# A change to a kernel

A Trainium2 kernel in raw Bass. Each change is traced through the code before it is run; then its result is given, and at the end why.

## The inputs

From the reference program:

~~~python
kernel_name = 'mk_dlrm_tower_d1_rec_r8_5f7763'
~~~

The reference program's inputs, by name, type and shape:

~~~text
r_dense: float32 [512, 128]
ids: int32 [512, 26]
tbl_0: float32 [125000, 128]
tbl_1: float32 [12500, 128]
tbl_2: float32 [1000, 128]
tbl_3: float32 [12500, 128]
tbl_4: float32 [1000, 128]
tbl_5: float32 [12500, 128]
tbl_6: float32 [12500, 128]
tbl_7: float32 [12500, 128]
tbl_8: float32 [1000, 128]
tbl_9: float32 [1000, 128]
tbl_10: float32 [12500, 128]
tbl_11: float32 [12500, 128]
tbl_12: float32 [12500, 128]
tbl_13: float32 [12500, 128]
tbl_14: float32 [1000, 128]
tbl_15: float32 [1000, 128]
tbl_16: float32 [1250, 128]
tbl_17: float32 [1250, 128]
tbl_18: float32 [1250, 128]
tbl_19: float32 [1000, 128]
tbl_20: float32 [1000, 128]
tbl_21: float32 [1250, 128]
tbl_22: float32 [1000, 128]
tbl_23: float32 [1000, 128]
tbl_24: float32 [1000, 128]
tbl_25: float32 [1000, 128]
W_top1: float32 [479, 512]
b_top1: float32 [512]
W_top2: float32 [512, 256]
b_top2: float32 [256]
W_top3: float32 [256, 1]
~~~

## The kernel

This version passes the check below.

~~~python
import concourse.bass as bass
from concourse import mybir
from contextlib import ExitStack
BATCH = 512
TABLES = 26
DIM = 128
VECTORS = TABLES + 1
HIDDEN1, HIDDEN2 = 512, 256
PAIRS = VECTORS * (VECTORS - 1) // 2
TILE = 128
TILES = BATCH // TILE
LAST = TILES - 1
QUADS = 4
QUAD = 32
GROUPS = TILE // QUADS
HALF = GROUPS // 2
SLABS = 3
FOLDED = SLABS * QUADS
K1 = SLABS + 1
CHUNKS1, CHUNKS2 = HIDDEN1 // 128, HIDDEN2 // 128
ROWS = [125000, 12500, 1000, 12500, 1000, 12500, 12500, 12500, 1000, 1000, 12500, 12500, 12500, 12500,
        1000, 1000, 1250, 1250, 1250, 1000, 1000, 1250, 1000, 1000, 1000, 1000]
LOOKUPS = 12
LOOK_GROUPS = [(0, 1), (2, 3), (4, 5), (6, 7), (8, 9), (10, 11)]
NGROUPS = len(LOOK_GROUPS)
LATE = list(LOOK_GROUPS[-1])
LOOKED_UP = [f for f in range(TABLES) if ROWS[f] == min(ROWS)][:LOOKUPS]
GATHERED = [f for f in range(TABLES) if f not in LOOKED_UP]
NG = len(GATHERED)
assert [i for g in LOOK_GROUPS for i in g] == list(range(LOOKUPS))
WARM_UP = 34
CHUNKS = 8
HALF_TABLE = CHUNKS // 2
PIECE = 2
TABLE_PARTS = min(ROWS) // CHUNKS
LOADED_PARTS = 128
PADDING = (LOADED_PARTS - TABLE_PARTS) * CHUNKS
ONEHOT_RING = 10
TABLE_RING = 3
ROW_TILES = 2
SET = 4
FIRST_TABLES = GATHERED + [LOOKED_UP[i] for i in LATE]
LOOK_COLUMN = [12, 13, 14, 1, 2, 3, 4, 5, 6, 7, 10, 11]
SET_COLUMN = [15, 19, 23, 8]
TWICE = [0, 12, 1, 2, 14]
GRAM_ROWS = list(range(VECTORS)) + TWICE
assert len(GRAM_ROWS) == QUAD
ORDER = [0] * VECTORS
for i, column in enumerate(LOOK_COLUMN):
    ORDER[column] = LOOKED_UP[i] + 1
for g, f in enumerate(GATHERED):
    ORDER[SET_COLUMN[g // SET] + g % SET] = f + 1
assert sorted(ORDER) == list(range(VECTORS))
CHOICES = [(VECTORS - FOLDED, FOLDED), (0, FOLDED), (FOLDED, VECTORS - 2 * FOLDED)]
LEFT_OUT = [(QUAD - 1, c) for c in range(QUADS - 1, FOLDED, QUADS)]
def assign_pairs():
    cells = {}
    for r, n in enumerate(GRAM_ROWS):
        for k, (first, width) in enumerate(CHOICES):
            for c in range(width):
                if first + c != n and (r, c) not in LEFT_OUT:
                    cells.setdefault((min(n, first + c), max(n, first + c)), []).append((r, c, k))
    taken = {}
    def give(pair, seen):
        for r, c, k in cells[pair]:
            if (r, c) not in seen:
                seen.add((r, c))
                if (r, c) not in taken or give(taken[r, c][0], seen):
                    taken[r, c] = (pair, k)
                    return True
        return False
    for pair in sorted(cells):
        assert give(pair, set())
    assert len(taken) == PAIRS
    return taken
def tile_tables(t):
    return FIRST_TABLES if t == 0 else GATHERED
def tile_set(t, k):
    n = len(tile_tables(t))
    return list(range(SET * k, min(SET * k + SET, n)))
NSETS = -(-NG // SET)
assert NSETS == -(-len(FIRST_TABLES) // SET)
W1_SPACING, W1_FROM, W2_FROM = 2, CHUNKS * 3 + 4, CHUNKS * 4 + 6
PLACES = 2
def tables_before(g):
    return sum(len(members) for members in LOOK_GROUPS[:g])
def high_pieces(g, c=CHUNKS):
    return -(-c // PIECE) if g == 0 else CHUNKS // PIECE + g
def low_pieces(g, c=CHUNKS):
    return CHUNKS // PIECE * g + -(-c // PIECE)
def place(i):
    return (i // 2) % 2, i % 2
def first_sample(g):
    return TILE if g == NGROUPS - 1 else 0
def turned_item(t, k):
    return 1 + t * NSETS + k
KEPT_TILE0 = tables_before(NGROUPS - 2) + 2
KEPT_TILE1 = KEPT_TILE0 + 4
KEPT_ALL = KEPT_TILE1 + 2
def slab_rows(s):
    return QUAD - 1 if s == QUADS - 1 else QUAD
def build(nc, dense, ids, lookup_ids, row_ids, tables, stacked, w1, w2, b2, w3, choose, y):
    fp32, fp32r, i32 = mybir.dt.float32, mybir.dt.float32r, mybir.dt.int32
    ALU = mybir.AluOpType
    ACT = mybir.ActivationFunctionType
    with ExitStack() as ctx:
        def sb(name, shape, dt=fp32):
            return ctx.enter_context(nc.sbuf_tensor(name, shape, dt))
        def ps(name, shape):
            return ctx.enter_context(nc.psum_tensor(name, shape, fp32))
        def sem(name):
            return ctx.enter_context(nc.semaphore(name))
        identity = sb("identity", [128, 128])
        ids_all = sb("ids_all", [TILE, len(LATE) + TILES * NG], i32)
        dense_rows = sb("dense_rows", [TILE, TILES, DIM])
        row_ids_sb = sb("row_ids_sb", [TABLE_PARTS, CHUNKS])
        table_sb = [sb(f"table_sb{i}", [LOADED_PARTS, 2, CHUNKS, DIM]) for i in range(TABLE_RING)]
        ids_sb = [sb(f"ids_sb{i}", [LOADED_PARTS, 2, BATCH], i32) for i in range(2)]
        high = [sb(f"high{i}", [TABLE_PARTS, 2, CHUNKS, DIM], fp32r) for i in range(2)]
        low = [sb(f"low{i}", [TABLE_PARTS, 2, CHUNKS, DIM], fp32r) for i in range(2)]
        onehot = sb("onehot", [TABLE_PARTS, ONEHOT_RING, 2, BATCH], fp32r)
        rows = sb("rows", [TILE, ROW_TILES, len(FIRST_TABLES), DIM])
        dense_t = sb("dense_t", [DIM, BATCH])
        vectors = sb("vectors", [DIM, BATCH, QUAD])
        pairs = [sb(f"pairs{i}", [128, SLABS, TILE]) for i in range(2)]
        choose_sb = sb("choose_sb", [128, 2 * FOLDED], i32)
        w1_sb = sb("w1_sb", [128, K1, HIDDEN1])
        w2_sb = sb("w2_sb", [128, CHUNKS1, HIDDEN2])
        b2_sb = sb("b2_sb", [128, CHUNKS2])
        w3_sb = sb("w3_sb", [128, CHUNKS2])
        assert FOLDED * GROUPS <= CHUNKS1 * DIM and TILE == DIM
        h1 = [table_sb[0][:, i, 0:CHUNKS1, :] for i in range(2)]
        h2 = table_sb[0][:, 0, CHUNKS1:CHUNKS1 + CHUNKS2, :]
        y_sb = table_sb[0][0:1, 1, CHUNKS1:2 * CHUNKS1, :].rearrange("p c d -> p (c d)")
        folded = [table_sb[1][:, i, 0:CHUNKS1, :].rearrange("p c d -> p (c d)")[:, 0:FOLDED * GROUPS]
                  .rearrange("p (c g) -> p c g", g=GROUPS) for i in range(2)]
        turned = [ps(f"turned{i}", [DIM, SET, TILE]) for i in range(2)]
        gram = ps("gram", [128, 2, HALF, 32])
        kept_ps = [ps(f"kept_ps{i}", [DIM, BATCH]) for i in range(4)]
        assert place(LOOKUPS - 1) == (1, 1)
        h1_ps = [kept_ps[0], kept_ps[1]]
        y_ps = kept_ps[2]
        h2_ps = kept_ps[3]
        layer1_last_ps = [turned[0][:, 0, :], turned[1][:, 0, :], h1_ps[1][:, 0:TILE], h1_ps[0][:, 0:TILE]]
        y_last_ps = gram[:, 1].rearrange("p g c -> p (g c)")[0:1, 0:TILE]
        layer2_last_ps = [gram[:, 0].rearrange("p g c -> p (g c)")[:, 0:TILE], h2_ps[:, 0:TILE]]
        s_ids = sem("s_ids")
        s_dense = sem("s_dense")
        s_mask = sem("s_mask")
        s_w1 = sem("s_w1")
        s_w2 = sem("s_w2")
        s_b2 = sem("s_b2")
        s_w3 = sem("s_w3")
        s_out = sem("s_out")
        s_gathered = [[sem(f"s_gathered{t}_{k}") for k in range(NSETS)] for t in range(TILES)]
        s_identity = sem("s_identity")
        s_pairs_init = sem("s_pairs_init")
        s_row_ids = sem("s_row_ids")
        s_first_tables = [sem(f"s_first_tables{h}") for h in range(2)]
        s_table = [sem(f"s_table{p}") for p in range(NGROUPS)]
        s_lookup_ids = [sem(f"s_lookup_ids{p}") for p in range(NGROUPS)]
        s_high = sem("s_high")
        s_low = sem("s_low")
        s_onehot = sem("s_onehot")
        s_onehot_read = sem("s_onehot_read")
        s_kept_act = sem("s_kept_act")
        s_turned = sem("s_turned")
        s_vec = sem("s_vec")
        s_gram = sem("s_gram")
        s_chosen = sem("s_chosen")
        s_folded = sem("s_folded")
        s_pairs_act = sem("s_pairs_act")
        s_pairs_dve = sem("s_pairs_dve")
        s_h1_ps = sem("s_h1_ps")
        s_h1 = sem("s_h1")
        s_h2_ps = sem("s_h2_ps")
        s_h2 = sem("s_h2")
        s_y_ps = sem("s_y_ps")
        s_y = sem("s_y")
        block = ctx.enter_context(nc.Block())
        def broadcast_ids(g):
            members = LOOK_GROUPS[g]
            a, n = members[0], len(members)
            slot, at = place(a)
            return ids_sb[slot][:, at:at + n, :], lookup_ids[a:a + n, :].partition_broadcast(LOADED_PARTS)
        def table_place(g):
            a, n = LOOK_GROUPS[g][0], len(LOOK_GROUPS[g])
            return table_sb[(a // 2) % TABLE_RING][0:TABLE_PARTS, a % 2:a % 2 + n]
        def high_place(g):
            a, n = LOOK_GROUPS[g][0], len(LOOK_GROUPS[g])
            return high[place(a)[0]][:, a % 2:a % 2 + n]
        def low_place(g):
            a, n = LOOK_GROUPS[g][0], len(LOOK_GROUPS[g])
            return low[place(a)[0]][:, a % 2:a % 2 + n]
        def bank(i):
            return kept_ps[2 * place(i)[0] + place(i)[1]]
        @block.sync
        def _(sp):
            def load_ids(g):
                if g >= PLACES:
                    sp.wait_ge(s_onehot, CHUNKS * (g - 1))
                to, source = broadcast_ids(g)
                sp.dma_start(to, source).then_inc(s_lookup_ids[g], 16)
            def load_tables(g):
                if g >= TABLE_RING:
                    sp.wait_ge(s_low, low_pieces(g - 3))
                for i in LOOK_GROUPS[g]:
                    r = i * min(ROWS)
                    sp.dma_start(table_sb[(i // 2) % TABLE_RING][:, i % 2],
                                 stacked[r:r + LOADED_PARTS * CHUNKS, :].rearrange("(p c) d -> p c d", c=CHUNKS))\
                      .then_inc(s_table[g], 16)
            def load_first_half_tables(h):
                a, b = h * HALF_TABLE, h * HALF_TABLE + HALF_TABLE
                for i in LOOK_GROUPS[0]:
                    r = i * min(ROWS)
                    sp.dma_start(table_sb[0][:, i, a:b],
                                 stacked[r:r + LOADED_PARTS * CHUNKS, :].rearrange("(p c) d -> p c d", c=CHUNKS)[:, a:b])\
                      .then_inc(s_first_tables[h], 16)
            sp.dma_start(ids_all[:], ids).then_inc(s_ids, 16)
            load_first_half_tables(0)
            load_first_half_tables(1)
            load_ids(1)
            load_tables(1)
            sp.dma_start(dense_rows[:], dense.rearrange("(j p) d -> p j d", p=TILE)).then_inc(s_dense, 16)
            for g in range(2, NGROUPS):
                load_tables(g)
                load_ids(g)
            sp.dma_start(choose_sb[:], choose).then_inc(s_mask, 16)
            for k in range(K1):
                sp.wait_ge(s_onehot_read, W1_FROM + W1_SPACING * k)
                sp.dma_start(w1_sb[:, k, :], w1[:, k, :]).then_inc(s_w1, 16)
            sp.wait_ge(s_onehot_read, W2_FROM)
            sp.dma_start(w2_sb[:], w2.rearrange("(k p) n -> p k n", p=128)).then_inc(s_w2, 16)
            sp.dma_start(b2_sb[:], b2).then_inc(s_b2, 16)
            sp.dma_start(w3_sb[:], w3).then_inc(s_w3, 16)
            sp.wait_ge(s_y, 2)
            sp.dma_start(y.rearrange("b o -> o b"), y_sb[:]).then_inc(s_out, 16)
            sp.wait_ge(s_out, 16)
        @block.gpsimd
        def _(pool):
            pool.memset(identity[:], 0.0).then_inc(s_identity, 1)
            pool.wait_ge(s_identity, 1)
            pool.affine_select(out=identity[:], in_=identity[:], compare_op=ALU.not_equal, fill=1.0, base=0,
                               pattern=[[-1, 128]], channel_multiplier=1).then_inc(s_identity, 1)
            pool.wait_ge(s_ids, 16)
            for t in range(TILES):
                first_id = 0 if t == 0 else len(LATE) + t * NG
                for k in range(NSETS):
                    if t >= ROW_TILES:
                        pool.wait_ge(s_turned, turned_item(t - ROW_TILES, k) + 1)
                    for g in tile_set(t, k):
                        pool.indirect_dma_start(rows[:, t % ROW_TILES, g, :], None, tables[tile_tables(t)[g]],
                                                bass.IndirectOffsetOnAxis(ids_all[:, first_id + g:first_id + g + 1], 0))\
                            .then_inc(s_gathered[t][k], 16)
        @block.tensor
        def _(pe):
            def turn_dense():
                pe.wait_ge(s_dense, 16)
                for j in range(TILES):
                    last = pe.transpose(turned[0][:, j, :], dense_rows[:, j, :], identity[:])
                last.then_inc(s_turned, 1)
            def turn(t, k):
                n = turned_item(t, k)
                pe.wait_ge(s_gathered[t][k], 16 * len(tile_set(t, k)))
                if n >= 2:
                    pe.wait_ge(s_vec, n - 1)
                for i, g in enumerate(tile_set(t, k)):
                    last = pe.transpose(turned[n % 2][:, i, :], rows[:, t % ROW_TILES, g, :], identity[:])
                last.then_inc(s_turned, 1)
            def look_ready(g):
                if g >= PLACES:
                    pe.wait_ge(s_kept_act, tables_before(g - 1))
                if g > 0:
                    pe.wait_ge(s_high, high_pieces(g))
            def look_high(g, c):
                n, first = CHUNKS * g + c, first_sample(g)
                if g == 0 and c % PIECE == 0:
                    pe.wait_ge(s_high, high_pieces(g, c + 1))
                pe.wait_ge(s_onehot, n + 1)
                for j, i in enumerate(LOOK_GROUPS[g]):
                    slot, at = place(i)
                    pe.matmul(bank(i)[:, first:], high[slot][:, at, c, :], onehot[:, n % ONEHOT_RING, j, first:],
                              start=(c == 0), stop=False)
            def look_low(g, c):
                n, first = CHUNKS * g + c, first_sample(g)
                pe.wait_ge(s_low, low_pieces(g, c + 1))
                for j, i in enumerate(LOOK_GROUPS[g]):
                    slot, at = place(i)
                    last = pe.matmul(bank(i)[:, first:], low[slot][:, at, c, :], onehot[:, n % ONEHOT_RING, j, first:],
                                     start=False, stop=(c == CHUNKS - 1))
                last.then_inc(s_onehot_read, 1)
            def look(g, a, b):
                if a == 0:
                    look_ready(g)
                for c in range(a, b):
                    look_high(g, c)
                    look_low(g, c)
            def gram_half(t, h):
                if h == 0:
                    pe.wait_ge(s_vec, turned_item(t, NSETS - 1) + 1)
                if t >= 1:
                    pe.wait_ge(s_folded, 2 * t + (h - 1))
                for g in range(HALF):
                    for q in range(QUADS):
                        v = vectors[:, t * TILE + q * GROUPS + h * HALF + g, :]
                        last = pe.matmul(gram[q * QUAD:q * QUAD + QUAD, h, g, 0:VECTORS], v, v[:, 0:VECTORS],
                                         start=True, stop=True)
                last.then_inc(s_gram, 1)
            def layer1_out(t, c):
                return layer1_last_ps[c] if t == LAST else h1_ps[t % 2][:, c * TILE:c * TILE + TILE]
            def layer1_dense(t):
                if t >= 2:
                    pe.wait_ge(s_h1, t - 1)
                for c in range(CHUNKS1):
                    pe.matmul(layer1_out(t, c), w1_sb[:, SLABS, c * 128:c * 128 + 128],
                              dense_t[:, t * TILE:t * TILE + TILE], start=(c == 0), stop=False)
            def layer1_dense_last(a, b):
                pe.wait_ge(s_h1, LAST if b == CHUNKS1 else LAST - 1)
                for c in range(a, b):
                    pe.matmul(layer1_out(LAST, c), w1_sb[:, SLABS, c * 128:c * 128 + 128],
                              dense_t[:, LAST * TILE:LAST * TILE + TILE], start=True, stop=False)
            def layer1_pairs(t, a, b):
                if a == 0:
                    pe.wait_ge(s_pairs_act, t + 1)
                    pe.wait_ge(s_pairs_dve, t + 1)
                for c in range(a, b):
                    for k in range(SLABS):
                        ends_bank = (c, k) == (CHUNKS1 - 1, SLABS - 1)
                        last = pe.matmul(layer1_out(t, c), w1_sb[:, k, c * 128:c * 128 + 128], pairs[t % 2][:, k, :],
                                         start=False, stop=ends_bank)
                if b == CHUNKS1:
                    last.then_inc(s_h1_ps, 1)
            def layer2(t, a, b):
                if a == 0:
                    pe.wait_ge(s_h1, t + 1)
                    if t >= 1:
                        pe.wait_ge(s_h2, t)
                for c in range(a, b):
                    for k in range(CHUNKS1):
                        last = pe.matmul(h2_ps[:, c * TILE:c * TILE + TILE], w2_sb[:, k, c * 128:c * 128 + 128],
                                         h1[t % 2][:, k, :], start=(k == 0), stop=(k == CHUNKS1 - 1))
                if b == CHUNKS2:
                    last.then_inc(s_h2_ps, 1)
            def layer3(t):
                pe.wait_ge(s_h2, t + 1)
                for k in range(CHUNKS2):
                    last = pe.matmul(y_ps[0:1, t * TILE:t * TILE + TILE], w3_sb[:, k:k + 1], h2[:, k, :],
                                     start=(k == 0), stop=(k == CHUNKS2 - 1))
                last.then_inc(s_y_ps, 1)
            def layers_last():
                t = LAST
                pe.wait_ge(s_pairs_act, t + 2)
                pe.wait_ge(s_pairs_dve, t + 2)
                for c in range(CHUNKS1):
                    for k in range(SLABS):
                        last = pe.matmul(layer1_out(t, c), w1_sb[:, k, c * 128:c * 128 + 128], pairs[t % 2][:, k, :],
                                         start=False, stop=(k == SLABS - 1))
                    last.then_inc(s_h1_ps, 1)
                    if c == 1:
                        layer3(t - 1)
                for c in range(CHUNKS2):
                    for k in range(CHUNKS1):
                        if c == 0:
                            pe.wait_ge(s_h1, t + (k + 1))
                        last = pe.matmul(layer2_last_ps[c], w2_sb[:, k, c * 128:c * 128 + 128], h1[t % 2][:, k, :],
                                         start=(k == 0), stop=(k == CHUNKS1 - 1))
                    last.then_inc(s_h2_ps, 1)
                for k in range(CHUNKS2):
                    pe.wait_ge(s_h2, t + (k + 1))
                    last = pe.matmul(y_last_ps, w3_sb[:, k:k + 1], h2[:, k, :], start=(k == 0), stop=(k == CHUNKS2 - 1))
                last.then_inc(s_y_ps, 1)
            pe.wait_ge(s_identity, 2)
            for j in range(WARM_UP):
                pe.transpose(turned[1][:, j % SET, :], identity[:], identity[:])
            look(0, 0, 8)
            turn_dense()
            look(1, 0, 4)
            turn(0, 0)
            look(1, 4, 8)
            turn(0, 1)
            look(2, 0, 4)
            turn(0, 2)
            look(2, 4, 8)
            turn(0, 3)
            look(3, 0, 8)
            turn(1, 0)
            look(4, 0, 4)
            turn(1, 1)
            look(4, 4, 8)
            turn(1, 2)
            g = NGROUPS - 1
            look(g, 0, 2)
            pe.wait_ge(s_kept_act, KEPT_TILE0)
            gram_half(0, 0)
            look(g, 2, 5)
            turn(1, 3)
            gram_half(0, 1)
            look(g, 5, 8)
            turn(2, 0)
            pe.wait_ge(s_w1, 16 * K1)
            pe.wait_ge(s_kept_act, KEPT_TILE1)
            layer1_dense(0)
            gram_half(1, 0)
            turn(2, 1)
            layer1_dense(1)
            layer1_pairs(0, 0, 2)
            gram_half(1, 1)
            layer1_pairs(0, 2, 4)
            turn(2, 2)
            turn(2, 3)
            pe.wait_ge(s_kept_act, KEPT_ALL)
            pe.wait_ge(s_w2, 16)
            pe.wait_ge(s_w3, 16)
            layer2(0, 0, 2)
            gram_half(2, 0)
            layer1_pairs(1, 0, 2)
            layer3(0)
            layer1_dense(2)
            gram_half(2, 1)
            layer1_pairs(1, 2, 4)
            turn(3, 0)
            layer2(1, 0, 2)
            turn(3, 1)
            layer3(1)
            layer1_pairs(2, 0, 2)
            turn(3, 2)
            turn(3, 3)
            gram_half(LAST, 0)
            layer1_pairs(2, 2, 4)
            layer1_dense_last(0, 3)
            gram_half(LAST, 1)
            layer1_dense_last(3, 4)
            layer2(2, 0, 2)
            layers_last()
        def set_columns(t, k):
            a, n = SET_COLUMN[k], len(tile_set(t, k))
            return vectors[:, t * TILE:t * TILE + TILE, a:a + n].rearrange("p b v -> p v b")
        def move(copy, t, s, q, a, b):
            return copy(pairs[t % 2][s * QUAD:s * QUAD + slab_rows(s), :, q * GROUPS + a:q * GROUPS + b],
                        folded[t % 2][q * QUAD:q * QUAD + slab_rows(s), s:FOLDED:QUADS, a:b])
        ACT_MOVES = [(s, q) for s in range(QUADS) for q in (0, 1)]
        DVE_MOVES = [(s, q) for s in range(QUADS) for q in (2, 3)]
        @block.scalar
        def _(act):
            to, source = broadcast_ids(0)
            act.dma_start(to, source).then_inc(s_lookup_ids[0], 16)
            act.dma_start(row_ids_sb[:], row_ids).then_inc(s_row_ids, 16)
            act.wait_ge(s_identity, 2)
            act.activation(dense_t[0:1, 0:1], identity[0:1, 0:1], ACT.Abs)
            def split_high(g):
                act.wait_ge(s_table[g], 16 * len(LOOK_GROUPS[g]))
                if g >= PLACES:
                    act.wait_ge(s_onehot_read, CHUNKS * (g - 1))
                act.copy(high_place(g), table_place(g)).then_inc(s_high, 1)
            def split_high_first():
                for c in range(0, CHUNKS, PIECE):
                    act.wait_ge(s_first_tables[c // HALF_TABLE], 16 * len(LOOK_GROUPS[0]))
                    act.copy(high_place(0)[:, :, c:c + PIECE], table_place(0)[:, :, c:c + PIECE]).then_inc(s_high, 1)
            def take_kept(g, a=0, b=BATCH):
                act.wait_ge(s_onehot_read, CHUNKS * (g + 1))
                for i in LOOK_GROUPS[g]:
                    column = LOOK_COLUMN[i]
                    if column in TWICE:
                        act.copy(vectors[:, a:b, VECTORS + TWICE.index(column)], bank(i)[:, a:b])
                    act.copy(vectors[:, a:b, column], bank(i)[:, a:b]).then_inc(s_kept_act, 1)
            def take_dense():
                act.wait_ge(s_turned, 1)
                act.copy(dense_t[:], turned[0][:].rearrange("p j b -> p (j b)"))
                act.copy(vectors[:, :, VECTORS + TWICE.index(0)], turned[0][:].rearrange("p j b -> p (j b)"))
                act.copy(vectors[:, :, 0], turned[0][:].rearrange("p j b -> p (j b)")).then_inc(s_vec, 1)
            def take_set(t, k):
                n = turned_item(t, k)
                act.wait_ge(s_turned, n + 1)
                act.copy(set_columns(t, k), turned[n % 2][:, 0:len(tile_set(t, k)), :]).then_inc(s_vec, 1)
            def move_pairs(t):
                if t >= 2:
                    act.wait_ge(s_h1_ps, t - 1)
                act.wait_ge(s_folded, 2 * t + 2)
                for s, q in ACT_MOVES:
                    last = move(act.copy, t, s, q, 0, GROUPS)
                last.then_inc(s_pairs_act, 1)
            def move_half(t, h):
                if t >= 2:
                    act.wait_ge(s_h1_ps, t - 1)
                act.wait_ge(s_folded, 2 * t + (h + 1))
                for s, q in ACT_MOVES:
                    last = move(act.copy, t, s, q, h * HALF, h * HALF + HALF)
                last.then_inc(s_pairs_act, 1)
            def relu1(t):
                act.wait_ge(s_h1_ps, t + 1)
                if t >= 2:
                    act.wait_ge(s_h2_ps, t - 1)
                act.activation(h1[t % 2][:].rearrange("p c b -> p (c b)"), h1_ps[t % 2][:], ACT.Relu).then_inc(s_h1, 1)
            def relu2(t):
                act.wait_ge(s_h2_ps, t + 1)
                if t >= 1:
                    act.wait_ge(s_y_ps, t)
                for c in range(CHUNKS2):
                    last = act.activation(h2[:, c, :], h2_ps[:, c * TILE:c * TILE + TILE], ACT.Relu,
                                          bias=b2_sb[:, c:c + 1])
                last.then_inc(s_h2, 1)
            split_high_first()
            split_high(1)
            take_kept(0)
            take_dense()
            split_high(2)
            take_set(0, 0)
            take_kept(1)
            take_set(0, 1)
            split_high(3)
            take_set(0, 2)
            take_kept(2)
            take_set(0, 3)
            split_high(4)
            take_kept(3)
            split_high(5)
            take_set(1, 0)
            take_set(1, 1)
            take_kept(4, 0, TILE)
            take_kept(4, TILE, BATCH)
            take_set(1, 2)
            take_set(1, 3)
            act.wait_ge(s_pairs_init, 1)
            take_kept(5, TILE, 2 * TILE)
            move_pairs(0)
            take_set(2, 0)
            take_set(2, 1)
            take_kept(5, 2 * TILE, BATCH)
            relu1(0)
            take_set(2, 2)
            take_set(2, 3)
            move_pairs(1)
            act.wait_ge(s_b2, 16)
            relu2(0)
            move_pairs(2)
            relu1(1)
            relu2(1)
            move_half(3, 0)
            relu1(2)
            move_half(3, 1)
            relu2(2)
            act.wait_ge(s_h2_ps, LAST - 1)
            for c in range(CHUNKS1):
                act.wait_ge(s_h1_ps, LAST + c + 1)
                act.activation(h1[LAST % 2][:, c, :], layer1_last_ps[c], ACT.Relu).then_inc(s_h1, 1)
            act.wait_ge(s_y_ps, LAST)
            for c in range(CHUNKS2):
                act.wait_ge(s_h2_ps, LAST + c + 1)
                act.activation(h2[:, c, :], layer2_last_ps[c], ACT.Relu, bias=b2_sb[:, c:c + 1]).then_inc(s_h2, 1)
        @block.vector
        def _(dve):
            def one_hot(g, c):
                a, n = LOOK_GROUPS[g][0], len(LOOK_GROUPS[g])
                slot, at = place(a)
                if c == 0:
                    dve.wait_ge(s_lookup_ids[g], 16)
                chunk = CHUNKS * g + c
                if chunk >= ONEHOT_RING:
                    dve.wait_ge(s_onehot_read, chunk - ONEHOT_RING + 1)
                first = first_sample(g)
                dve.tensor_scalar(onehot[:, chunk % ONEHOT_RING, 0:n, first:], ids_sb[slot][0:TABLE_PARTS, at:at + n, first:],
                                  row_ids_sb[:, c:c + 1], None, ALU.is_equal).then_inc(s_onehot, 1)
            def split_low(g, c):
                e = c + PIECE
                if g == 0 or c == 0:
                    dve.wait_ge(s_high, high_pieces(g, e))
                dve.tensor_tensor(low_place(g)[:, :, c:e], table_place(g)[:, :, c:e],
                                  high_place(g)[:, :, c:e].bitcast(fp32), ALU.subtract).then_inc(s_low, 1)
            def fold(t, h):
                dve.wait_ge(s_gram, 2 * t + (h + 1))
                if t >= 2:
                    dve.wait_ge(s_pairs_act, t - 1)
                half = folded[t % 2][:, :, h * HALF:h * HALF + HALF]
                columns = gram[:, h].rearrange("p g c -> p c g")
                (a, n), (b, m), (c, k) = CHOICES
                dve.tensor_copy(half[:, 0:n], columns[:, a:a + n]).then_inc(s_chosen, 1)
                dve.wait_ge(s_chosen, 2 * (2 * t + h) + 1)
                dve.copy_predicated(half[:, 0:m], choose_sb[:, 0:m].unsqueeze(2).to_broadcast([128, m, HALF]),
                                    columns[:, b:b + m]).then_inc(s_chosen, 1)
                dve.wait_ge(s_chosen, 2 * (2 * t + h) + 2)
                dve.copy_predicated(half[:, 0:k], choose_sb[:, FOLDED:FOLDED + k].unsqueeze(2).to_broadcast([128, k, HALF]),
                                    columns[:, c:c + k]).then_inc(s_folded, 1)
            def move_pairs(t):
                if t >= 2:
                    dve.wait_ge(s_h1_ps, t - 1)
                dve.wait_ge(s_folded, 2 * t + 2)
                for s, q in DVE_MOVES:
                    last = move(dve.tensor_copy, t, s, q, 0, GROUPS)
                last.then_inc(s_pairs_dve, 1)
            def take_set(t, k):
                n = turned_item(t, k)
                dve.wait_ge(s_vec, n)
                dve.wait_ge(s_turned, n + 1)
                dve.tensor_copy(set_columns(t, k), turned[n % 2][:, 0:len(tile_set(t, k)), :]).then_inc(s_vec, 1)
            def move_half(t, h):
                dve.wait_ge(s_folded, 2 * t + (h + 1))
                dve.wait_ge(s_h1_ps, t - 1)
                for s, q in DVE_MOVES:
                    last = move(dve.tensor_copy, t, s, q, h * HALF, h * HALF + HALF)
                last.then_inc(s_pairs_dve, 1)
            dve.memset(pairs[0][:], 1.0)
            dve.memset(pairs[1][:], 1.0).then_inc(s_pairs_init, 1)
            dve.wait_ge(s_row_ids, 16)
            for g in range(NGROUPS):
                if g >= PLACES:
                    dve.wait_ge(s_onehot_read, CHUNKS * (g - 1))
                for c in range(CHUNKS):
                    one_hot(g, c)
                    if (c + 1) % PIECE == 0:
                        split_low(g, c + 1 - PIECE)
            dve.wait_ge(s_pairs_init, 1)
            dve.wait_ge(s_mask, 16)
            for t in range(LAST):
                fold(t, 0)
                fold(t, 1)
                move_pairs(t)
            for k in range(NSETS):
                take_set(LAST, k)
            for h in range(2):
                fold(LAST, h)
                move_half(LAST, h)
            dve.wait_ge(s_y_ps, LAST)
            dve.tensor_copy(y_sb[:, 0:LAST * TILE], y_ps[0:1, 0:LAST * TILE]).then_inc(s_y, 1)
            dve.wait_ge(s_y_ps, TILES)
            dve.tensor_copy(y_sb[:, LAST * TILE:], y_last_ps).then_inc(s_y, 1)
def kernel(**inputs):
    import numpy as np
    import concourse.bacc as bacc
    from concourse.bass_utils import run_bass_kernel_spmd
    w_top1 = np.asarray(inputs["W_top1"])
    w1 = np.zeros((128, K1, HIDDEN1), w_top1.dtype)
    choose = np.zeros((128, 2 * FOLDED), np.int32)
    taken = assign_pairs()
    for r, n in enumerate(GRAM_ROWS):
        for c in range(FOLDED):
            if (r, c) in taken:
                pair, k = taken[r, c]
                a, b = sorted(ORDER[m] for m in pair)
                w1[c % QUADS * QUAD + r, c // QUADS] = w_top1[a * VECTORS - a * (a + 1) // 2 + b - a - 1]
            else:
                k = 0 if CHOICES[0][0] + c != n else 1
            if k > 0:
                choose[r::QUAD, (k - 1) * FOLDED + c] = 1
    r, c = LEFT_OUT[0]
    w1[c % QUADS * QUAD + r, c // QUADS] = np.asarray(inputs["b_top1"])
    w1[:, SLABS] = w_top1[PAIRS:]
    arrays = {
        "dense": np.asarray(inputs["r_dense"]),
        "ids": np.concatenate([np.asarray(inputs["ids"])[:TILE, GATHERED + [LOOKED_UP[i] for i in LATE]],
                               np.asarray(inputs["ids"])[TILE:, GATHERED].reshape(LAST, TILE, NG).transpose(1, 0, 2)
                               .reshape(TILE, LAST * NG)], 1),
        "lookup_ids": np.ascontiguousarray(np.asarray(inputs["ids"])[:, LOOKED_UP].T),
        "row_ids": np.arange(TABLE_PARTS * CHUNKS, dtype=np.float32).reshape(TABLE_PARTS, CHUNKS),
        "w1": w1,
        "w2": np.asarray(inputs["W_top2"]),
        "b2": np.ascontiguousarray(np.asarray(inputs["b_top2"]).reshape(CHUNKS2, 128).T),
        "w3": np.ascontiguousarray(np.asarray(inputs["W_top3"]).reshape(CHUNKS2, 128).T),
        "choose": choose,
    }
    arrays["stacked"] = np.concatenate([np.asarray(inputs[f"tbl_{f}"]) for f in LOOKED_UP]
                                       + [np.zeros((PADDING, DIM), np.float32)])
    for f in range(TABLES):
        arrays[f"table{f}"] = np.asarray(inputs[f"tbl_{f}"])
    nc = bacc.Bacc("TRN2", target_bir_lowering=False, num_devices=1)
    ins = {n: nc.dram_tensor(n, a.shape, mybir.dt.from_np(a.dtype), kind="ExternalInput").ap()
           for n, a in arrays.items()}
    y = nc.dram_tensor("y", (BATCH, 1), mybir.dt.float32, kind="ExternalOutput").ap()
    build(nc, ins["dense"], ins["ids"], ins["lookup_ids"], ins["row_ids"],
          [ins[f"table{f}"] for f in range(TABLES)],
          ins["stacked"], ins["w1"], ins["w2"], ins["b2"], ins["w3"], ins["choose"], y)
    return run_bass_kernel_spmd(nc, [arrays], core_ids=[0]).results[0]["y"]
~~~

## The check

Each version is built for the chip and then run in the instruction-level simulator with its race detector on. The run must end, and the outputs must be finite and agree with the reference within bounds. A version can fail by a data race, a semaphore race, a deadlock, NaN or inf, wrong values, a read of memory that it has not written, or a refusal by the build. The simulator fills memory that was never written with NaN and refuses most reads of bytes that still belong to an earlier tile. The race detector takes semaphore waits and drains, with what follows from them, as order. Queue order serves between TensorE's matmuls and transposes, except in the row-tile case below; on another engine it does not order a compute instruction's write after an earlier compute instruction's read, whatever the distance. It also counts as data races, when nothing orders them, two engines on one PSUM bank and 32-partition quadrant, reads included; two matmuls from different row tiles of one tiling mode into one bank and quadrant; and two Pool instructions in which different Q7 cores both read or both write the same 16 partitions, the cores being counted from each operand's start partition. A wait on an engine's compute instruction covers its earlier compute instructions. Most reads of SBUF or PSUM bytes last written under another tensor's name are refused, padding included.

## Change 1, to the kernel above

~~~diff
--- before.py
+++ after.py
@@ -166,11 +166,13 @@
         s_kept_act = sem("s_kept_act")
         s_turned = sem("s_turned")
         s_vec = sem("s_vec")
+        s_vec_dve = sem("s_vec_dve")
         s_gram = sem("s_gram")
         s_chosen = sem("s_chosen")
         s_folded = sem("s_folded")
         s_pairs_act = sem("s_pairs_act")
         s_pairs_dve = sem("s_pairs_dve")
+        s_pairs_pool = sem("s_pairs_pool")
         s_h1_ps = sem("s_h1_ps")
         s_h1 = sem("s_h1")
         s_h2_ps = sem("s_h2_ps")
@@ -262,7 +264,9 @@
             def turn(t, k):
                 n = turned_item(t, k)
                 pe.wait_ge(s_gathered[t][k], 16 * len(tile_set(t, k)))
-                if n >= 2:
+                if t == LAST and k >= 2:
+                    pe.wait_ge(s_vec_dve, k - 1)
+                elif n >= 2:
                     pe.wait_ge(s_vec, n - 1)
                 for i, g in enumerate(tile_set(t, k)):
                     last = pe.transpose(turned[n % 2][:, i, :], rows[:, t % ROW_TILES, g, :], identity[:])
@@ -296,7 +300,10 @@
                     look_high(g, c)
                     look_low(g, c)
             def gram_half(t, h):
-                if h == 0:
+                if h == 0 and t == LAST:
+                    pe.wait_ge(s_vec, turned_item(t, 0) + 1)
+                    pe.wait_ge(s_vec_dve, NSETS - 1)
+                elif h == 0:
                     pe.wait_ge(s_vec, turned_item(t, NSETS - 1) + 1)
                 if t >= 1:
                     pe.wait_ge(s_folded, 2 * t + (h - 1))
@@ -351,6 +358,7 @@
                 t = LAST
                 pe.wait_ge(s_pairs_act, t + 2)
                 pe.wait_ge(s_pairs_dve, t + 2)
+                pe.wait_ge(s_pairs_pool, 2)
                 for c in range(CHUNKS1):
                     for k in range(SLABS):
                         last = pe.matmul(layer1_out(t, c), w1_sb[:, k, c * 128:c * 128 + 128], pairs[t % 2][:, k, :],
@@ -440,6 +448,17 @@
                         folded[t % 2][q * QUAD:q * QUAD + slab_rows(s), s:FOLDED:QUADS, a:b])
         ACT_MOVES = [(s, q) for s in range(QUADS) for q in (0, 1)]
         DVE_MOVES = [(s, q) for s in range(QUADS) for q in (2, 3)]
+        POOL_LAST = [(2, 1), (3, 1), (2, 3), (3, 3)]
+        ACT_LAST = [m for m in ACT_MOVES if m not in POOL_LAST]
+        DVE_LAST = [m for m in DVE_MOVES if m not in POOL_LAST]
+        @block.gpsimd
+        def _(pool):
+            for h in range(2):
+                pool.wait_ge(s_h1_ps, LAST - 1)
+                pool.wait_ge(s_folded, 2 * LAST + (h + 1))
+                for s, q in POOL_LAST:
+                    last = move(pool.tensor_copy, LAST, s, q, h * HALF, h * HALF + HALF)
+                last.then_inc(s_pairs_pool, 1)
         @block.scalar
         def _(act):
             to, source = broadcast_ids(0)
@@ -483,7 +502,7 @@
                 if t >= 2:
                     act.wait_ge(s_h1_ps, t - 1)
                 act.wait_ge(s_folded, 2 * t + (h + 1))
-                for s, q in ACT_MOVES:
+                for s, q in ACT_LAST:
                     last = move(act.copy, t, s, q, h * HALF, h * HALF + HALF)
                 last.then_inc(s_pairs_act, 1)
             def relu1(t):
@@ -532,9 +551,10 @@
             move_pairs(1)
             act.wait_ge(s_b2, 16)
             relu2(0)
+            relu1(1)
             move_pairs(2)
-            relu1(1)
             relu2(1)
+            take_set(3, 2)
             move_half(3, 0)
             relu1(2)
             move_half(3, 1)
@@ -589,13 +609,12 @@
                 last.then_inc(s_pairs_dve, 1)
             def take_set(t, k):
                 n = turned_item(t, k)
-                dve.wait_ge(s_vec, n)
                 dve.wait_ge(s_turned, n + 1)
-                dve.tensor_copy(set_columns(t, k), turned[n % 2][:, 0:len(tile_set(t, k)), :]).then_inc(s_vec, 1)
+                dve.tensor_copy(set_columns(t, k), turned[n % 2][:, 0:len(tile_set(t, k)), :]).then_inc(s_vec_dve, 1)
             def move_half(t, h):
                 dve.wait_ge(s_folded, 2 * t + (h + 1))
                 dve.wait_ge(s_h1_ps, t - 1)
-                for s, q in DVE_MOVES:
+                for s, q in DVE_LAST:
                     last = move(dve.tensor_copy, t, s, q, h * HALF, h * HALF + HALF)
                 last.then_inc(s_pairs_dve, 1)
             dve.memset(pairs[0][:], 1.0)
@@ -614,7 +633,7 @@
                 fold(t, 0)
                 fold(t, 1)
                 move_pairs(t)
-            for k in range(NSETS):
+            for k in (0, 1, 3):
                 take_set(LAST, k)
             for h in range(2):
                 fold(LAST, h)
~~~

### Trace

**1. The diff, hunk by hunk.**
- Semaphores `s_vec_dve` and `s_pairs_pool` are added.
- `turn`: for t = 3, k >= 2, the wait moves from `s_vec` to `s_vec_dve >= k - 1`. PSUM `turned[0/1]`.
- `gram_half(3, 0)`: waits `s_vec >= 14` and `s_vec_dve >= 3`.
- `layers_last`: adds `s_pairs_pool >= 2`.
- A second `@block.gpsimd` body copies four (s, q) blocks per half from `folded[1]` to `pairs[1]`.
- ACT `move_half` uses `ACT_LAST`.
- ACT order: `relu1(1)` goes before `move_pairs(2)`; `take_set(3, 2)` is added after `relu2(1)`.
- DVE `take_set` drops `dve.wait_ge(s_vec, n)` and increments `s_vec_dve`; DVE `move_half` uses `DVE_LAST`.
- The DVE loop takes k in (0, 1, 3).

**2. Counts of `s_vec` and `s_vec_dve`.** NG = 14, NSETS = 4, `turned_item(3, k)` = 13, 14, 15, 16. On ACT `take_dense` gives 1 and twelve sets give 13; the new `take_set(3, 2)` gives 14. DVE brings `s_vec_dve` to 1 (k=0), 2 (k=1), 3 (k=3). Each semaphore has one incrementing engine, in queue order, so no wait can be met by a different engine's increment. The final needs, 14 and 3, are exactly reached.

**3. Is `turned` overwritten before it is read?**
- `turn(3, 0)`: n = 13, `turned[1]`, waits `s_vec >= 12`, so items 0..11 are taken; item 11 was the last in that bank.
- `turn(3, 1)`: n = 14, `turned[0]`, waits 13, so item 12 is taken.
- `turn(3, 2)`: n = 15, `turned[1]`, last held item 13, read by DVE k=0; `s_vec_dve >= 1` is that copy.
- `turn(3, 3)`: n = 16, `turned[0]`, item 14, read by DVE k=1; `s_vec_dve >= 2`.

Each transpose follows the read it displaces. ACT reads item 15 in `turned[1]` after `s_turned >= 16`, behind PE's wait on DVE's item 13 read, so ACT and DVE do not meet in that bank. DVE's item 16 is in the other bank.

**4. Does dropping DVE's `s_vec` wait lose an order?** The remaining `dve.wait_ge(s_turned, n + 1)` means PE did the transpose, after PE's own wait on the previous occupant. The columns written are 15–18, 19–22 and 8–9 by DVE and 23–26 by ACT: disjoint. Nothing read tile 3's columns earlier. For `fold(3, h)` writing `folded[1]`, the tile 1 readers are covered: ACT's by `s_pairs_act >= 2`, DVE's own through PE's `s_pairs_dve >= 2` in `layer1_pairs(1, ...)`, then `s_gram >= 7`. The lost wait carried nothing else.

**5. Gram of tile 3.** `v` reads all 32 columns. `s_vec >= 14` covers ACT's earlier instructions, including dense, kept and TWICE columns; `s_vec_dve >= 3` covers DVE's three sets. After it, `layer1_dense_last` writes `turned[0]` and `turned[1]`: items 15 and 16 have both been read by then, on the same two waits.

**6. Could the ACT reorder deadlock?** `relu1(1)` needs `s_h1_ps >= 2`, from `layer1_pairs(1, 2, 4)`. Before that PE passes `layer3(0)` (`s_h2 >= 1`, from `relu2(0)`, earlier on ACT), `layer1_dense(2)` (`s_h1 >= 1`, `relu1(0)`), and `gram_half(2, 1)` (`s_folded >= 4`, from `fold(1, 1)`). None needs `move_pairs(2)`. Next, `move_pairs(2)` needs `s_folded >= 6`: grams 5 and 6 are already issued. `relu2(1)` needs `s_h2_ps >= 2`; PE reaches `layer2(1)` after `turn(3, 0)`, which waits only for `s_vec` 12 and its gather.

Then PE: `turn(3, 1)`, `layer3(1)` (`relu2(1)`), `layer1_pairs(2, 0, 2)` (three moves each from ACT and DVE, done without PE's help), `turn(3, 2)`. DVE reaches k=0 after `move_pairs(2)`, so `s_vec_dve` reaches 1 and 2. ACT gets `s_turned` 16 and gives `s_vec` 14; `gram_half(3, 0)` runs, `fold(3, 0)` gives 7, and `move_half(3, 0)` proceeds. `relu1(2)` follows `layer1_pairs(2, 2, 4)`, and `gram_half(3, 1)` needs only `s_folded >= 6`. The chain ends without a cycle.

**7. Does the early `relu1(1)` touch something still in use?** It writes `h1[1]` over `table_sb[0]`, last read by group 3's splits. DVE's `s_low` for that group was waited by PE before `s_h1_ps` reached 2, and ACT's own split reads are behind the same PE waits. It reads `h1_ps[1]`, whose next PE write is `layer1_last_ps[2]`, behind `s_h1 >= 2`.

**8. Pool copies: coverage and shapes.** `ACT_LAST` has 6 entries, without (2,1) and (3,1); `DVE_LAST` has 6, without (2,3) and (3,3); `POOL_LAST` holds those four. That is 16 distinct blocks. Shapes are [32, 3, 16] or [31, 3, 16], fp32, SBUF to SBUF, so the PSUM ban the Trainium skill states for GpSimd is not met. Row 127 keeps its 1.0 for the bias, since s = 3 has 31 rows.

**9. Pool copies: order.** Writing `pairs[1]`: `s_h1_ps >= 2` means tile 1's matmuls finished, and those followed `s_pairs_act >= 2` and `s_pairs_dve >= 2`, which cover the old writes and DVE's memset. Reading `folded[1]`: `s_folded >= 7`, then 8, is DVE's last predicated copy of that half. `fold(3, 1)` writes g 16..31 while Pool reads 0..15. PE waits `s_pairs_pool >= 2` before its first tile 3 read of `pairs[1]`; 2 is Pool's total.

**10. Do different Q7 cores clash?** The Trainium skill says consecutive Pool instructions are no barrier between cores. Operands start at 32, 64 or 96; with cores counted from the start, the first 16 rows of a quadrant always go to the first core and the rest to the second. (2,1) and (3,1) both read quadrant 1 with the same split; (2,1) and (2,3) both write quadrant 2, likewise, at different columns. No Pool copy reads what Pool wrote. The earlier identity writes are ordered through `s_identity`, PE and DVE to `s_folded`.

**11. Can `@block.gpsimd` appear twice?** The second body's name `_` shadows nothing used. Whether a second registration appends to Pool's stream is not shown by the printed lines; appended, its waits follow the gathers, which need only tile 1 turns. This stays a residual risk, not a finding.

**12. Weighing.** No unordered pair, miscounted semaphore or cycle was found. The riskiest new access is Pool's write into `pairs[1]`, closed before by `pool.wait_ge(s_h1_ps, LAST - 1)` and after by `pe.wait_ge(s_pairs_pool, 2)`. The forecast is a pass, with the doubled engine body as the main doubt.

Verdict before the run: it passes the check (chance of passing: 85 in 100).

### Result

The version passed the check. It also gave the right result on a Trainium2 chip.

## Why change 1 passed

A near version failed with a semaphore race:

~~~text
SemaphoreRace: Activation (I-1516) increments semaphore 147:s_vec from 15 to 16 and is not ordered after PE (I-1187)'s wait for it >= 15, which can be met by DVE (I-1761) (incremented it to 15) and also by this update: on hardware the wait may pass after either.
~~~

From that version to this one:

~~~diff
--- before.py
+++ after.py
@@ -167,4 +167,5 @@
         s_turned = sem("s_turned")
         s_vec = sem("s_vec")
+        s_vec_dve = sem("s_vec_dve")
         s_gram = sem("s_gram")
         s_chosen = sem("s_chosen")
@@ -264,5 +265,7 @@
                 n = turned_item(t, k)
                 pe.wait_ge(s_gathered[t][k], 16 * len(tile_set(t, k)))
-                if n >= 2:
+                if t == LAST and k >= 2:
+                    pe.wait_ge(s_vec_dve, k - 1)
+                elif n >= 2:
                     pe.wait_ge(s_vec, n - 1)
                 for i, g in enumerate(tile_set(t, k)):
@@ -298,5 +301,8 @@
                     look_low(g, c)
             def gram_half(t, h):
-                if h == 0:
+                if h == 0 and t == LAST:
+                    pe.wait_ge(s_vec, turned_item(t, 0) + 1)
+                    pe.wait_ge(s_vec_dve, NSETS - 1)
+                elif h == 0:
                     pe.wait_ge(s_vec, turned_item(t, NSETS - 1) + 1)
                 if t >= 1:
@@ -604,8 +610,6 @@
             def take_set(t, k):
                 n = turned_item(t, k)
-                if k < 2:
-                    dve.wait_ge(s_vec, n)
                 dve.wait_ge(s_turned, n + 1)
-                dve.tensor_copy(set_columns(t, k), turned[n % 2][:, 0:len(tile_set(t, k)), :]).then_inc(s_vec, 1)
+                dve.tensor_copy(set_columns(t, k), turned[n % 2][:, 0:len(tile_set(t, k)), :]).then_inc(s_vec_dve, 1)
             def move_half(t, h):
                 dve.wait_ge(s_folded, 2 * t + (h + 1))
~~~

The easiest place to break was `turn(3, 3)`. It overwrites `turned[0]`, which held item 14, read by DVE's `take_set(LAST, 1)`. Change 1 puts item 15's copy on ACT, so two engines empty the banks, with no order between ACT's item 15 copy and DVE's copies of items 14 and 16.

In the near version both counted on `s_vec`. After 13, DVE's k = 0 copy gives 14. The wait for 15 (n = 16) can then be met by DVE's k = 1 copy or by ACT's `take_set(3, 2)`, which needs only `s_turned >= 16`, reached after `turn(3, 2)`. The message says this: PE's wait `>= 15` is met by DVE's increment "and also by this update" of Activation. Had ACT counted first, PE could have overwritten `turned[0]` while DVE still had to read it; no run shows that on the chip (not run).

`pe.wait_ge(s_vec_dve, k - 1)` prevents it: `s_vec_dve` is incremented by DVE alone, so 1 is its item 13 copy and 2 its item 14 copy. `gram_half(LAST, 0)` waits 14 on `s_vec` and 3 on `s_vec_dve`, each a full one-engine total. The rule, that a wait is a race when unordered increments of two engines can each meet it, comes from the message; the check's text only lists a semaphore race among the failures.

The trace in hindsight. The forecast was right. Step 2 decided it: "Each semaphore has one incrementing engine", and step 3 tied the values 1 and 2 to the reads of items 13 and 14.

Step 6 is false in "done without PE's help": `move_pairs(2)` waits for `s_h1_ps >= 1` and `s_folded >= 6`, both fed by PE. Its own earlier sentence notes that those grams are already issued, so no cycle follows.

Step 11 is false in "need only tile 1 turns": tile 2's gathers wait for tile 0 turns (`s_turned` 2 to 5), tile 3's for tile 1 (6 to 9). It also left open whether a second `@block.gpsimd` body is taken, resting on unprinted builder behaviour; the pass settles that.

To carry over. When a change moves one of several counted copies to another engine, check for each wait on the shared semaphore whether either engine's increment could supply its value, and, where the one increment is ordered neither after the wait nor after the increments that the wait counts, whether each engine's copies have a semaphore of their own.
